# A change to a kernel

A Trainium2 kernel in raw Bass. Each change is traced through the code before it is run; then its result is given, and at the end why.

## The inputs

From the reference program:

~~~python
kernel_name = 'mk_perceiver_d4_seqx_r8_8bc615'
~~~

The reference program's inputs, by name, type and shape:

~~~text
x: float32 [64, 32, 128]
ctx_1024: float32 [64, 257, 128]
mask_BxSxS2_bk1: bool [64, 32, 257]
mask_Bx1xSxS2_bf1: bool [64, 1, 32, 257]
L0_xattn_W_Q: float32 [1024, 128]
L0_xattn_b_Q: float32 [1024]
L0_xattn_W_K: float32 [1024, 128]
L0_xattn_b_K: float32 [1024]
L0_xattn_W_V: float32 [1024, 128]
L0_xattn_b_V: float32 [1024]
L0_xattn_W_out: float32 [128, 1024]
L0_xattn_b_out: float32 [128]
L0_attn_Wq: float32 [128, 1024]
L0_attn_bq: float32 [1024]
L0_attn_Wk: float32 [128, 1024]
L0_attn_bk: float32 [1024]
L0_attn_Wv: float32 [128, 1024]
L0_attn_bv: float32 [1024]
L0_attn_Wo: float32 [1024, 128]
L0_attn_bo: float32 [128]
L0_attn_W1: float32 [128, 512]
L0_attn_b1: float32 [512]
L0_attn_W2: float32 [512, 128]
L0_attn_b2: float32 [128]
L0_attn_g1: float32 [128]
L0_attn_be1: float32 [128]
L0_attn_g2: float32 [128]
L0_attn_be2: float32 [128]
L0_ffn_k0: bool [256, 512]
L0_ffn_k1: bool [512, 512]
L0_ffn_k2: bool [512, 128]
L0_ffn_s0: float32 []
L0_ffn_s1: float32 []
L0_ffn_s2: float32 []
L1_xattn_Wq: float32 [128, 128]
L1_xattn_bq: float32 [128]
L1_xattn_Wk: float32 [128, 128]
L1_xattn_bk: float32 [128]
L1_xattn_Wv: float32 [128, 128]
L1_xattn_bv: float32 [128]
L1_xattn_Wo: float32 [128, 128]
L1_xattn_bo: float32 [128]
L1_attn_norm_w: float32 [128]
L1_attn_norm_b: float32 [128]
L1_attn_qkv_w: float32 [384, 128]
L1_attn_qkv_b: float32 [384]
L1_attn_proj_w: float32 [128, 128]
L1_attn_proj_b: float32 [128]
L1_ffn_Wg: float32 [8, 128, 128]
L1_ffn_Wu: float32 [8, 128, 128]
L1_ffn_Wd: float32 [8, 128, 128]
L1_ffn_Wr: float32 [128, 8]
L1_ffn_temperature: float32 [1]
L2_xattn_Wq: float32 [32, 128]
L2_xattn_bq: float32 [32]
L2_xattn_Wk: float32 [32, 128]
L2_xattn_bk: float32 [32]
L2_xattn_Wv: float32 [128, 128]
L2_xattn_bv: float32 [128]
L2_attn_Wq: float32 [128, 128]
L2_attn_bq: float32 [128]
L2_attn_Wkv_down: float32 [128, 32]
L2_attn_bkv_down: float32 [32]
L2_attn_Wkv_up: float32 [32, 256]
L2_attn_bkv_up: float32 [256]
L2_attn_Wo: float32 [128, 128]
L2_attn_bo: float32 [128]
L2_ffn_Wc: float32 [128, 32, 4]
L2_ffn_bc: float32 [32, 4]
L2_ffn_W1: float32 [32, 4, 128, 32]
L2_ffn_b1: float32 [32, 4, 32]
L2_ffn_W2: float32 [32, 4, 128, 32]
L2_ffn_b2: float32 [32, 4, 128]
L3_xattn_Wq: float32 [128, 128]
L3_xattn_Wk: float32 [128, 8]
L3_xattn_Wv: float32 [128, 8]
L3_xattn_Wp: float32 [128, 128]
L3_xattn_bp: float32 [128]
L3_attn_in_proj_w: float32 [384, 128]
L3_attn_in_proj_b: float32 [384]
L3_attn_out_proj_w: float32 [128, 128]
L3_attn_out_proj_b: float32 [128]
L3_attn_Qp_w: float32 [64, 128]
L3_attn_Qp_b: float32 [64]
L3_attn_Kp_w: float32 [64, 128]
L3_attn_Kp_b: float32 [64]
L3_attn_Vp_w: float32 [128, 128]
L3_attn_Vp_b: float32 [128]
L3_attn_lam: float32 []
L3_attn_ff1_w: float32 [512, 128]
L3_attn_ff1_b: float32 [512]
L3_attn_ff2_w: float32 [128, 512]
L3_attn_ff2_b: float32 [128]
L3_attn_ln1_g: float32 [128]
L3_attn_ln1_b: float32 [128]
L3_attn_ln2_g: float32 [128]
L3_attn_ln2_b: float32 [128]
L3_ffn_gru_w_ih: float32 [3072, 128]
L3_ffn_gru_w_hh: float32 [3072, 1024]
L3_ffn_expr_w: float32 [1024, 128]
L3_ffn_ctx_w: float32 [1024, 128]
L3_ffn_ctx_b: float32 [1024]
L3_ffn_gate_w: float32 [8, 256, 128]
L3_ffn_up_w: float32 [8, 256, 128]
L3_ffn_down_w: float32 [8, 128, 256]
L3_ffn_shared_gate_w: float32 [256, 128]
L3_ffn_shared_up_w: float32 [256, 128]
L3_ffn_shared_down_w: float32 [128, 256]
~~~

## The kernel

This version passes the check below. Parts that the changes do not touch are left out, as marked.

~~~python
from contextlib import ExitStack
import numpy as np
import concourse.bass as bass
from concourse import mybir
F32 = mybir.dt.float32
BF16 = mybir.dt.bfloat16
U8 = mybir.dt.uint8
ALU = mybir.AluOpType
ACT = mybir.ActivationFunctionType
AX = mybir.AxisListType
P = 128
BATCH = 64
SEQ = 32
CTX = 257
NTOK = BATCH * SEQ
NT = NTOK // P
BPT = P // SEQ
H = 16
R4 = 4 * P
# ... lines 20 to 38 left out
    def __init__(self, prog, name, total, unit=1):
        self.prog, self.name, self.key, self.total, self.unit = prog, name, SHARED.get(name, name), total, unit
        self.sem, self.base = prog.counter(name, total * unit)
        self.count = 0
    def up(self):
        self.count += 1
        return self.sem
    def wait_ge(self, e, n):
        assert n <= self.total, (self.name, n, self.total)
        if n > 0 and self.prog.seen.get((id(e), self.key), 0) < self.base + n * self.unit:
            self.prog.seen[id(e), self.key] = self.base + n * self.unit
            e.wait_ge(self.sem, self.base + n * self.unit)
# ... lines 51 to 54 left out
        self.low, self.high, self.stages, self.names = ARENA_LOW, ARENA_HIGH, [], 0
        self.X = self.fixed("X", [P, NTOK])
        self.y = self.fixed("y", [P, NTOK])
        self.yT = self.fixed("yT", [P, NTOK])
# ... lines 59 to 63 left out
        self.banks = ctx.enter_context(nc.psum_tensor("banks", [P, 8 * 512], F32))
        self.bank = [self.banks[:, 512 * n:512 * n + 512] for n in range(8)]
# ... lines 66 to 113 left out
class Stage:
    TURN_BANKS = (0, 1, 2, 3)
    def __init__(self, prog, prefix):
        self.prog, self.nc, self.bank, self.index = prog, prog.nc, prog.bank, len(prog.stages)
# ... lines 118 to 123 left out
    def sb(self, name, shape, dt=F32):
        n = size_of(shape, dt)
        at = self.prog.low + self.used if self.left else self.prog.high - self.used - n
        self.used += n
        assert self.used <= self.prog.high - self.prog.low, (name, self.used)
        return self.prog.place(name, shape, dt, at)
    def sig(self, name, total, unit=1):
        return self.prog.tally(name, total, unit)
# ... lines 132 to 143 left out
    def weights_wait(self, e):
        self.weights_in.wait_ge(e, len(self.loads))
# ... lines 146 to 165 left out
    def norm_dve_rows(self, e):
        for q in self.own_quarters():
            self.prog.norm_rows(e, self.index, q)
# ... lines 169 to 182 left out
    def norm_act_yT(self, e, quarters=range(4)):
        p = self.prog
        for q in quarters:
            self.n_turned.wait_ge(e, q + 1)
            e.copy(p.yT[:, q * 512:(q + 1) * 512], p.bank[self.TURN_BANKS[q]][:, :]).then_inc(self.n_yT.up(), 1)
    def norm_pe(self, e, quarters=range(4)):
        p = self.prog
        p.constants_made.wait_ge(e, 1)
        for q in quarters:
            for r in range(4):
                t = 4 * q + r
                p.rowed.wait_ge(e, NT * self.index + t + 1)
                i = e.transpose(p.bank[self.TURN_BANKS[q]][:, r * P:(r + 1) * P], p.y[:, t * P:(t + 1) * P], p.ident[:, :])
            i.then_inc(self.n_turned.up(), 1)
    def pe_early(self, e):
        self.norm_pe(e, (0, 1, 2))
# ... lines 199 to 204 stand in the diff
    def act(self, e):
        pass
    def dve(self, e):
        pass
    def pool(self, e):
        pass
    def sp_first(self, e):
        pass
    def sp(self, e):
        pass
# ... lines 215 to 238 left out
    def act(self, e):
        self.var.wait_ge(e, self.std.count + 1)
        e.activation(self.rstd[:, :], self.rstd[:, :], ACT.Sqrt).then_inc(self.std.up(), 1)
# ... lines 242 to 254 left out
class SoftmaxCrossAttention(Stage):
    UNITS, AHEAD, RING, G = 2 * BPT, 3, 4, 2 * P
    S_BANK, T_BANK, AV, X_BANK = 1, 5, 7, 0
    def __init__(self, prog, prefix, names, scale, mask, masked_to):
# ... lines 259 to 261 left out
        self.scale, self.mask, self.masked_to = scale, mask, masked_to
        self.ctx_kv, self.ctx_T = prog.a["ctx_1024"], prog.a["ctx_T"]
        two_heads = lambda t: t[:, :].rearrange("p (s d) -> p s d", s=H // 2)
        sb, sig = self.sb, self.sig
        W = H // 2 * P
# ... lines 267 to 274 left out
        self.A, self.M = sb("A", [P, H * P]), sb("M", [P, H * P])
# ... lines 276 to 278 left out
        RING = self.RING
        self.qh = [sb("qh", [P, BPT * H * SEQ]) for _ in range(2)]
        self.p_last = [sb("p_last", [P, BPT * 4]) for _ in range(2)]
        self.p_diag, self.of_batch, self.bo_rows = sb("p_diag", [P, P]), sb("of_batch", [BPT * 4, P]), sb("bo_rows", [P, P])
# ... lines 283 to 290 left out
        self.c, self.g, self.g0 = sb("c", [P, H]), sb("g", [P, H]), sb("g0", [P, H // 4])
        self.r_all = [sb("r_all", [P, BPT * 4]) for _ in range(2)]
# ... lines 293 to 303 left out
        self.folded_q, self.q_ready = sig("folded_q", 4 * NT), sig("q_ready", 4 * NT)
# ... lines 305 to 316 left out
    def pe_early(self, e):
        pass
    def act_early(self, e):
        pass
    def pe(self, e):
        p, bank = self.prog, self.bank
# ... lines 323 to 446 left out
        bank = self.bank
# ... lines 448 to 501 left out
        bank = self.bank
# ... lines 503 to 659 left out
class HeadCrossAttention(Stage):
    X_BANK, T_BANK, AV, RING, PROBS, V_RING = 4, 5, 7, 4, 5, 7
    TURN_BANKS = (0, 1, 7, 3)
    BIG = 2.0 ** 100
    def __init__(self, prog, prefix, mats, biases, scale, mask=None, masked_to=None):
        super().__init__(prog, prefix)
        a, w, sb, sig = prog.a, self.w, self.sb, self.sig
        self.scale, self.mask, self.masked_to, self.biased = scale, mask, masked_to, len(biases) == 4
# ... lines 668 to 681 left out
        self.of_batch, self.p_diag = sb("of_batch", [P, BPT]), sb("p_diag", [P, P])
# ... lines 683 to 697 left out
        G = BATCH
# ... lines 699 to 706 left out
        self.q_mm, self.q_taken, self.q_ready = sig("q_mm", NT), sig("q_taken", NT), sig("q_ready", NT)
# ... lines 708 to 716 left out
        p, bank = self.prog, self.bank
# ... lines 718 to 838 left out
        bank = self.bank
# ... lines 840 to 894 left out
        p, bank = self.prog, self.bank
# ... lines 896 to 1137 left out
class L0Attention(Stage):
    C, DH, ROUNDS = 8, 64, NT // 4
    CHUNK_AT = {2: 0, 3: 1, 4: 2, 5: 3, 6: 4}
    VALUES, TURNS = 2, 3
    TURN_BANKS = (1, 2, 3, 6)
    def __init__(self, prog, prefix):
        super().__init__(prog, prefix)
        w, sb, sig = self.w, self.sb, self.sig
        self.Wq, self.Wk, self.Wv, self.Wo = (self.rows(n, w[n]) for n in ("Wq", "Wk", "Wv", "Wo"))
        self.W1, self.W2 = self.rows("W1", w["W1"]), self.rows("W2", w["W2"])
        self.bq, self.bk, self.b1 = (self.columns(n, w[n]) for n in ("bq", "bk", "b1"))
# ... lines 1149 to 1176 left out
    def pe(self, e):
        self.weights_wait(e)
# ... lines 1179 to 1182 left out
        for r in range(self.ROUNDS):
# ... lines 1184 to 1209 left out
            self.turn_x1(e, r)
# ... lines 1211 to 1216 stand in the diff
    def features(self, e, r, c):
        f = 16 * r + 2 * c
        for t, W in enumerate((self.Wq, self.Wk)):
            self.n_yT.wait_ge(e, r + t + 1 if r == 0 else 4)
            self.feature_ready.wait_ge(e, f + t - (1 if r else 3))
            e.matmul(self.feature_bank(r, c, t)[:, :], W[:, c * P:(c + 1) * P], self.prog.yT[:, r * R4:(r + 1) * R4],
                     start=True, stop=True).then_inc(self.feature_mm.up(), 1)
    def values(self, e, r, s, n):
        self.values_ready.wait_ge(e, 8 * r + 2 * s + n)
        self.x1T_ready.wait_ge(e, r)
        self.n_yT.wait_ge(e, 4)
        e.matmul(self.bank[self.VALUES][:, :], self.prog.yT[:, r * R4 + s * P:r * R4 + (s + 1) * P],
                 self.Wv[:, n * 512:(n + 1) * 512], start=True, stop=True).then_inc(self.value_mm.up(), 1)
    def weights(self, e, r, u):
# ... lines 1231 to 1235 left out
        for q in range(4):
            for b in range(BPT):
                at = slice((4 * j + q) * R4 + s * P + b * SEQ, (4 * j + q) * R4 + s * P + (b + 1) * SEQ)
# ... lines 1239 to 1259 left out
    def project(self, e, r, s, n):
# ... lines 1261 to 1263 left out
        self.n_yT.wait_ge(e, 4)
# ... lines 1265 to 1297 left out
    def act(self, e):
        self.norm_act_std(e)
        self.weights_wait(e)
# ... lines 1301 to 1304 left out
        for r in range(self.ROUNDS):
# ... lines 1306 to 1330 left out
            e.activation(self.x1T[:, :], self.bank[self.VALUES][:, :], ACT.Identity, bias=self.be1_col[:, 0:1],
                         scale=self.g1_col[:, 0:1]).then_inc(self.x1T_ready.up(), 1)
# ... lines 1333 to 1337 left out
            for k in range(4):
                self.w1_mm.wait_ge(e, 4 * r + k + 1)
                e.activation(self.hT[:, k * R4:(k + 1) * R4], self.bank[4 + k][:, :], ACT.Gelu,
# ... lines 1341 to 1346 stand in the diff
        self.onto_mm.wait_ge(e, 4 * r + s - 1)
        e.copy(self.oT[s % 2][:, n * 512:(n + 1) * 512], self.turns_bank(s, n)[:, :]).then_inc(self.oT_ready.up(), 1)
# ... lines 1349 to 1354 left out
    def exp_feature(self, e, r, c, t):
        f, b = 16 * r + 2 * c + t, (self.bq, self.bk)[t]
# ... lines 1357 to 1361 left out
        bank = self.feature_bank(r, c, 1)
        e.activation(bank[:, :], bank[:, :], ACT.Relu, bias=self.bk[:, c:c + 1]).then_inc(self.key_relu.up(), 1)
    def dve(self, e):
# ... lines 1365 to 1368 left out
        self.weights_wait(e)
        for c in range(self.C):
            self.make_features(e, 0, c)
        for r in range(self.ROUNDS):
# ... lines 1373 to 1404 left out
            e.tensor_tensor(four(self.s1), four(self.s1), row4(self.be1_b2), ALU.add)
# ... lines 1406 to 1411 stand in the diff
        self.second_norm(e, self.ROUNDS - 1, 1)
        self.last_add(e)
    def last_add(self, e):
        norm, at = self.norm, lambda u: slice(u * P, (u + 1) * P)
        x = self.prog.X[:, (self.ROUNDS - 1) * R4:self.ROUNDS * R4]
        for u in range(4):
            e.scalar_tensor_tensor(self.s2[:, at(u)], self.s2[:, at(u)], norm.mv[:, 2 * u:2 * u + 1], self.g2[:, :], ALU.subtract, ALU.mult)
# ... lines 1419 to 1462 left out
    def over_sums(self, e, r, u):
        s, j, z = u // 2, u % 2, (u // 2) % 2
        views = [self.bank[6 + odd][:, 0:4 * 65].rearrange("p (h j) -> p h j", h=4) for odd in range(2)]
        at = lambda odd: slice(4 * (2 * j + odd), 4 * (2 * j + odd) + 4)
# ... lines 1467 to 1474 left out
        for odd in range(2):
            e.tensor_tensor(self.o_tok[z][:, :].rearrange("p (j r o d) -> p j o r d", j=2, r=4, o=2)[:, j, odd], views[odd][:, :, 0:self.DH],
                            rec[:, at(odd)].unsqueeze(2).to_broadcast([P, 4, self.DH]), ALU.mult).then_inc(self.o_ready.up(), 1)
    def add_y(self, e, r, s):
        at = slice(s * P, (s + 1) * P)
        self.y_bo_ready.wait_ge(e, r + 1)
        self.onto_mm.wait_ge(e, 4 * r + s + 1)
        e.tensor_tensor(self.s1[:, at], self.bank[self.TURNS][:, 0:P], self.y_bo[r % 2][:, at], ALU.add).then_inc(self.bo_added.up(), 1)
# ... lines 1483 to 1485 left out
    def pool(self, e):
        p = self.prog
        self.weights_wait(e)
        e.tensor_tensor(self.be1_b2[:, :], self.be1[:, :], self.b2[:, :], ALU.add).then_inc(self.be1_b2_ready.up(), 1)
        p.rowed.wait_ge(e, NT * (self.index + 1))
        for r in range(self.ROUNDS):
            at = slice(r * R4, (r + 1) * R4)
# ... lines 1493 to 1495 left out
            x = p.X[:, at].rearrange("p (t d) -> p t d", d=P)
            e.tensor_tensor(x, x, row4(self.be2), ALU.add).then_inc(self.x_offset.up(), 1)
class L0Ffn(Stage):
    FC, ROUNDS, TURN_BANKS, PARTS = 4, NT // 4, (0, 1, 2, 7), 3
    def __init__(self, prog, prefix):
        super().__init__(prog, prefix)
        w, N, FC = self.w, self.ROUNDS, self.FC
        self.raw = [self.rows(f"k{n}", w[f"k{n}"], U8) for n in range(3)]
# ... lines 1504 to 1513 stand in the diff
        self.y_split, self.h_split = self.sig("y_split", N), self.sig("h_split", FC * N)
        self.mm0, self.relu0 = self.sig("ffn_mm0", FC * N), self.sig("ffn_relu0", FC * N)
        self.mm1, self.relu1 = self.sig("ffn_mm1", FC * N), self.sig("ffn_relu1", FC * N)
# ... lines 1517 to 1519 left out
    def split(self, e, x, rest, low):
        e.tensor_tensor(rest, x, self.high(x), ALU.subtract)
        e.drain()
# ... lines 1523 to 1530 stand in the diff
        self.first(e, 2)
        self.third(e, 0)
        self.second(e, 1)
        self.first(e, 3)
        self.third(e, 1)
        self.second(e, 2)
        self.second(e, 3)
        self.third(e, 2)
        self.third(e, 3)
    def first(self, e, r):
        self.signs_ready.wait_ge(e, 1)
        self.y_split.wait_ge(e, r + 1)
        at = slice(r * R4, (r + 1) * R4)
        parts = self.parts(self.prog.yT[:, at], self.y_rest[r % 2][:, :], self.y_low[r % 2][:, :])
        for c in range(self.FC):
            self.n_yT.wait_ge(e, max(r, c % 2) + 1)
            self.relu0.wait_ge(e, self.FC * r + c - 1)
            for n, part in enumerate(parts):
                i = e.matmul(self.bank[c % 2][:, :], self.W[0][:, c * P:(c + 1) * P], part, start=n == 0, stop=n == 2)
            i.then_inc(self.mm0.up(), 1)
    def second(self, e, r):
        FC = self.FC
        self.signs_ready.wait_ge(e, 3)
        self.n_yT.wait_ge(e, 3)
        of = lambda t, k: t[r % 2][:, k * R4:(k + 1) * R4]
        h0 = [self.h[n][0] for n in range(2)]
        for c in range(FC):
            self.relu1.wait_ge(e, FC * r + c - 1)
            for k in range(FC):
                self.h_split.wait_ge(e, FC * r + k + 1)
                for n, part in enumerate(self.parts(of(h0, k), of(self.h_rest, k), of(self.h_low, k))):
                    i = e.matmul(self.bank[2 + c % 2][:, :], self.W[1][:, k * 512 + c * P:k * 512 + (c + 1) * P], part,
                                 start=k == 0 and n == 0, stop=k == FC - 1 and n == 2)
            i.then_inc(self.mm1.up(), 1)
    def third(self, e, r):
        FC, h1 = self.FC, self.h[r % 2][1]
        self.relu1.wait_ge(e, FC * (r + 1))
        self.x_done.wait_ge(e, r - 1)
        for s in range(4):
            for c in range(FC):
# ... lines 1571 to 1579 stand in the diff
        self.norm_act_yT(e, (3,))
        self.relu_first(e, 2)
        self.relu_second(e, 1)
        self.relu_first(e, 3)
        self.relu_second(e, 2)
        self.next_root(e, 0)
        self.next_root(e, 1)
        self.relu_second(e, 3)
        self.next_root(e, 2)
    def relu_first(self, e, r):
        FC, h0 = self.FC, self.h[r % 2][0]
        for c in range(FC):
            self.mm0.wait_ge(e, FC * r + c + 1)
            self.mm1.wait_ge(e, FC * (r - 1))
            self.h_split.wait_ge(e, FC * (r - 1))
            e.activation(h0[:, c * R4:(c + 1) * R4], self.bank[c % 2][:, :], ACT.Relu, scale=self.scales[:, 0:1]).then_inc(self.relu0.up(), 1)
    def relu_second(self, e, r):
        FC, h1 = self.FC, self.h[r % 2][1]
        self.signs_ready.wait_ge(e, 3)
        self.mm2.wait_ge(e, r - 1)
        for c in range(FC):
            self.mm1.wait_ge(e, FC * r + c + 1)
            e.activation(h1[:, c * R4:(c + 1) * R4], self.bank[2 + c % 2][:, :], ACT.Relu, scale=self.scales[:, 1:2]).then_inc(self.relu1.up(), 1)
    def split_rows(self, e, r):
        self.n_yT.wait_ge(e, r + 1)
        self.mm0.wait_ge(e, self.FC * (r - 1))
        self.split(e, self.prog.yT[:, r * R4:(r + 1) * R4], self.y_rest[r % 2][:, :], self.y_low[r % 2][:, :]).then_inc(self.y_split.up(), 1)
    def split_hidden(self, e, r):
        FC = self.FC
        self.mm1.wait_ge(e, FC * (r - 1))
        for c in range(FC):
            at = slice(c * R4, (c + 1) * R4)
            self.relu0.wait_ge(e, FC * r + c + 1)
            self.split(e, self.h[r % 2][0][:, at], self.h_rest[r % 2][:, at], self.h_low[r % 2][:, at]).then_inc(self.h_split.up(), 1)
    def add_x(self, e, r):
        x = self.prog.X[:, r * R4:(r + 1) * R4]
        self.mm2.wait_ge(e, r + 1)
        e.scalar_tensor_tensor(x, self.bank[4 + r % 2][:, :], self.scales[:, 2:3], x, ALU.mult, ALU.add).then_inc(self.x_done.up(), 1)
# ... lines 1618 to 1634 stand in the diff
        self.split_hidden(e, 1)
        self.split_rows(e, 2)
        self.split_hidden(e, 2)
        self.add_x(e, 0)
        self.split_rows(e, 3)
        self.split_hidden(e, 3)
        self.add_x(e, 1)
        self.next_rows(e, 0)
        self.next_rows(e, 1)
        self.add_x(e, 2)
        self.next_rows(e, 2)
        self.add_x(e, 3)
class L1Attention(Stage):
# ... lines 1648 to 1650 left out
        w, sb, sig, N = self.w, self.sb, self.sig, self.GROUPS
# ... lines 1652 to 1668 left out
    def pe_early(self, e):
        pass
    def act_early(self, e):
        pass
    def pe(self, e):
        p, bank, N = self.prog, self.bank, self.GROUPS
        p.constants_made.wait_ge(e, 1)
        self.weights_wait(e)
        for n in range(2):
            e.matmul(bank[7][:, n:n + 1], self.qkvT[:, n * P:(n + 1) * P], self.gb[:, 0:1], start=True, stop=True)
        e.matmul(bank[7][:, P:2 * P], self.gb[:, 0:1].to_broadcast([P, P]), self.qkvT[:, 2 * P:3 * P], start=True, stop=True).then_inc(self.offset_mm.up(), 1)
        self.gained.wait_ge(e, 1)
        for step in range(N + 4):
# ... lines 1682 to 1722 left out
    def act(self, e):
        N = self.GROUPS
        self.again_act(e, 0)
        self.norm_act_std(e)
        self.again_act(e, 1)
        self.offset_ready.wait_ge(e, 1)
        for step in range(N + 4):
            g = step - 3
            if 0 <= g < N:
                self.attended.wait_ge(e, g + 1)
                self.output_done.wait_ge(e, g - 1)
                e.copy(self.oT[g % 2][:, :], self.bank[5][:, :]).then_inc(self.oT_ready.up(), 1)
            g = step - 5
            if 0 <= g < 3:
                self.next_root(e, g)
            g = step - 1
            if 0 <= g < N:
                for n, t in enumerate((self.qT, self.kT)):
                    self.qk_mm.wait_ge(e, 2 * g + n + 1)
                    self.scored.wait_ge(e, g - 1)
                    e.activation(t[g % 2][:, :], self.bank[1 + n][:, :], ACT.Identity, bias=self.bqk[:, n:n + 1]).then_inc(self.qk_ready.up(), 1)
            g = step
            if g < N:
                self.h_turned.wait_ge(e, g + 1)
                self.v_mm.wait_ge(e, g - 1)
                e.copy(self.hT[g % 2][:, :], self.bank[0][:, :]).then_inc(self.hT_ready.up(), 1)
# ... lines 1749 to 1754 left out
    def again_dve(self, e, n):
        p, at = self.prog, self.tiles_again(n)
# ... lines 1757 to 1782 left out
        for step in range(N + 4):
# ... lines 1784 to 1825 left out
class L1Ffn(Stage):
    E, I = 8, 128
# ... lines 1828 to 1830 left out
        w, sb, sig, E = self.w, self.sb, self.sig, self.E
# ... lines 1832 to 1846 left out
    def pe(self, e):
        bank, E, yT = self.bank, self.E, self.prog.yT
        self.weights_wait(e)
        for t in range(NT):
            if t == 12:
                self.norm_pe(e, (3,))
            self.n_yT.wait_ge(e, t // 4 + 1)
            i = e.matmul(bank[6][:, t * E:(t + 1) * E], yT[:, t * P:(t + 1) * P], self.Wr[:, :], start=True, stop=True)
        i.then_inc(self.routed.up(), 1)
        N = E * (NT // 4)
        for n in range(N + 1):
            if n < N:
                r, x, z = n // E, n % E, n % 2
                self.silu.wait_ge(e, n - 1)
                e.matmul(bank[z][:, :], self.Wg[:, x * P:(x + 1) * P], yT[:, r * R4:(r + 1) * R4], start=True, stop=True).then_inc(self.gate_mm.up(), 1)
                self.h_ready.wait_ge(e, n - 1)
                e.matmul(bank[2 + z][:, :], self.Wu[:, x * P:(x + 1) * P], yT[:, r * R4:(r + 1) * R4], start=True, stop=True).then_inc(self.up_mm.up(), 1)
            if n:
                n -= 1
                x, z = n % E, n % 2
                self.h_ready.wait_ge(e, n + 1)
                self.x_done.wait_ge(e, n - 3)
                if self.DOWN[n % 4] == 6:
                    self.inh_ready.wait_ge(e, 1)
                for s in range(4):
                    i = e.matmul(bank[self.DOWN[n % 4]][:, s * P:(s + 1) * P], self.h[z][:, s * P:(s + 1) * P], self.Wd[:, x * P:(x + 1) * P], start=True, stop=True)
                i.then_inc(self.down_mm.up(), 1)
    def act(self, e):
        W = self.wide
        self.norm_act_std(e)
        self.norm_act_yT(e, (3,))
        self.routed.wait_ge(e, 1)
        self.temp_ready.wait_ge(e, 1)
        e.activation(W["inh"][:, :], self.bank[6][:, 0:NT * self.E], ACT.Sigmoid, scale=self.temp[:, 0:1]).then_inc(self.inh_ready.up(), 1)
        self.dist_ready.wait_ge(e, 1)
        e.activation(W["dist"][:, :], W["dist"][:, :], ACT.Abs)
        e.drain()
        e.activation(W["wz"][:, :], W["dist"][:, :], ACT.Exp, scale=-1.0 / 0.1)
        e.activation(W["fb"][:, :], W["dist"][:, :], ACT.Exp, scale=-1.0 / 0.3)
        e.drain().then_inc(self.near_ready.up(), 1)
        for n in range(self.E * (NT // 4)):
            z = n % 2
            self.gate_mm.wait_ge(e, n + 1)
            self.down_mm.wait_ge(e, n - 1)
            e.activation(self.h[z][:, :], self.bank[z][:, :], ACT.Silu).then_inc(self.silu.up(), 1)
            if n == 27:
                for q in range(3):
                    self.next_root(e, q)
    def dve(self, e):
# ... lines 1896 to 1899 left out
        A = {n: t[:, :] for n, t in {**self.wide, **self.small}.items()}
# ... lines 1901 to 1934 left out
        for first in (0, 2):
# ... lines 1936 to 1969 left out
    def add_dve(self, e, n):
# ... lines 1971 to 1979 left out
            self.next_statistics(e, r)
        if r == 3 and 4 <= x < 7:
            self.next_rows(e, x - 4)
class L2CrossAttention(Stage):
    DQ, RING = 32, 6
    def __init__(self, prog, prefix):
        super().__init__(prog, prefix)
        w, sb, sig, DQ = self.w, self.sb, self.sig, self.DQ
        self.ctx_kv = prog.a["ctx_1024"]
        whole = lambda t: t[:, :]
        self.Wq, self.Wk, self.Wv = (self.weight(n, list(w[n].shape), whole, w[n]) for n in ("Wq", "Wk", "Wv"))
        self.bq, self.bk = self.columns("bq", w["bq"], DQ), self.columns("bk", w["bk"], DQ)
        self.bv = self.broadcast_row("bv", w["bv"])
        self.end_of_weights()
        self.A, self.WvT, self.cg, self.g0 = sb("A", [P, P]), sb("WvT", [P, P]), sb("cg", [P, 2]), sb("g0", [P, 1])
        self.bq_all, self.r_all, self.of_batch = sb("bq_all", [DQ, P]), sb("r_all", [P, NT]), sb("of_batch", [P, BPT])
        self.warm = sb("warm", [P, 1])
        self.kv = [sb("kv", [P, BPT * 2 * P]) for _ in range(self.RING)]
        self.kv_last = [sb("kv_last", [BPT, P]) for _ in range(self.RING)]
        two = lambda n, s: [sb(n, s) for _ in range(2)]
        self.zsum = sb("zsum", [P, NT])
        self.kvT, self.qf, self.z, self.z4 = two("kvT", [P, BPT * CTX]), two("qf", [P, P]), two("z", [P, CTX]), two("z4", [P, BPT])
# ... lines 2002 to 2015 stand in the diff
        self.copied.wait_ge(e, 1)
        b = bank[4]
        e.matmul(b[:, 0:P], self.Wq[:, :], self.Wk[:, :], start=True, stop=True)
        e.matmul(b[:, P:P + 1], self.Wk[:, :], self.bq[:, :], start=True, stop=True)
# ... lines 2020 to 2034 stand in the diff
                    continue
                z, k = t % 2, t % self.RING
                kv, kvT, zT = self.kv[k], self.kvT[z], self.zT[z]
                if phase == 0:
                    self.kv_loaded[k].wait_ge(e, 3 * (t // self.RING + 1))
                    for n in range(2):
# ... lines 2041 to 2044 left out
                                                kv[:, (c * BPT + 2 * n + r) * P:(c * BPT + 2 * n + r + 1) * P], p.ident[:, :])
# ... lines 2046 to 2051 stand in the diff
                    self.context_act.wait_ge(e, t + 1)
                    self.context_dve.wait_ge(e, t + 1)
# ... lines 2054 to 2074 left out
                if phase == 4:
                    self.U_ready.wait_ge(e, t + 1)
                    self.UT_ready.wait_ge(e, t)
                    e.transpose(bank[6][:, 0:P], self.U[z][:, :], p.ident[:, :]).then_inc(self.U_turned.up(), 1)
                if phase == 5:
# ... lines 2080 to 2092 stand in the diff
                    continue
                z = t % 2
                if phase == 0:
                    self.context_turned.wait_ge(e, 2 * t + 2)
                    self.scored.wait_ge(e, t - 1)
                    e.copy(self.kvT[z][:, :].rearrange("p (b s) -> p b s", b=BPT)[:, 2:4, 0:2 * P],
# ... lines 2099 to 2104 stand in the diff
                if phase == 3:
                    self.attended.wait_ge(e, t + 1)
                    self.U_turned.wait_ge(e, t - 1)
                    e.copy(self.U[z][:, :], self.bank[5][:, 0:P]).then_inc(self.U_ready.up(), 1)
                if phase == 4:
                    self.U_turned.wait_ge(e, t + 1)
                    self.output_done.wait_ge(e, t - 1)
                    e.copy(self.UT[z][:, :], self.bank[6][:, 0:P]).then_inc(self.UT_ready.up(), 1)
            if step == NT:
                self.next_root(e, 0)
                self.next_root(e, 1)
# ... lines 2116 to 2138 stand in the diff
                    continue
                z = t % 2
                T = self.kvT[z][:, :].rearrange("p (b s) -> p b s", b=BPT)
                if phase == 0:
                    self.context_turned.wait_ge(e, 2 * t + 1)
                    self.scored.wait_ge(e, t - 1)
                    e.tensor_copy(T[:, 0:2, 0:2 * P], bank[0][:, :].rearrange("p (b s) -> p b s", b=2)).then_inc(self.context_dve.up(), 1)
# ... lines 2146 to 2151 stand in the diff
                    self.z_turned.wait_ge(e, t - 1)
                    e.tensor_scalar(self.z4[z][:, :], self.of_batch[:, :], self.z[z][:, 2 * P:CTX], None, ALU.mult).then_inc(self.z4_ready.up(), 1)
# ... lines 2154 to 2164 left out
            t = step - 7
# ... lines 2166 to 2168 left out
            if step == NT + 1:
                self.next_rows(e, 0)
            if step == NT + 2:
# ... lines 2172 to 2177 stand in the diff
            self.bv_added.wait_ge(e, t + 1)
            e.tensor_tensor(x, x, self.t1[t % 2][:, :], ALU.add).then_inc(self.x_added.up(), 1)
    def sp(self, e):
        self.prog.closed.wait_ge(e, 4 * self.index)
        for t in range(NT):
            k = t % self.RING
            self.attended.wait_ge(e, t - self.RING + 1)
# ... lines 2185 to 2189 left out
class TurnedHeads:
    def __init__(self, stage, jobs, turn_banks, out_banks, scale, buffers, rows):
        sb, sig = stage.sb, stage.sig
        self.bank, self.turn_banks, self.out_banks, self.scale, self.ident = stage.bank, turn_banks, out_banks, scale, stage.prog.ident
# ... lines 2194 to 2227 left out
    def softmax_act(self, e, j):
        s = self.s[j % len(self.s)]
        self.s_ready.wait_ge(e, j + 1)
        e.activation(s[:, :], s[:, :], ACT.Exp, scale=self.scale).then_inc(self.s_exped.up(), 1)
    def turn_pe(self, e, j):
        bank, s = self.bank[self.turn_banks[j % len(self.turn_banks)]], self.s[j % len(self.s)]
# ... lines 2234 to 2243 left out
        bank, pT = self.bank[self.out_banks[j % len(self.out_banks)]], self.pT[j % 2]
# ... lines 2245 to 2255 left out
        bank, sm = self.bank[self.out_banks[j % len(self.out_banks)]], self.sum[j % 2]
# ... lines 2257 to 2263 left out
        sb, sig = stage.sb, stage.sig
# ... lines 2265 to 2293 left out
        bank, kh = self.bank[self.score_banks[j % 2]], self.kh[j % 2]
# ... lines 2295 to 2303 left out
        z, bank = j % 2, self.bank[self.score_banks[j % 2]]
# ... lines 2305 to 2316 left out
class L2Attention(Stage):
    DL, RING, PHASES, TURN = 32, 8, 12, 7.5
    def __init__(self, prog, prefix):
        super().__init__(prog, prefix)
        w, sb, sig, DL, RING = self.w, self.sb, self.sig, self.DL, self.RING
# ... lines 2322 to 2351 left out
        for step in range(NT + self.PHASES - 1):
# ... lines 2353 to 2356 left out
    def pe(self, e):
        p, bank, attn = self.prog, self.bank, self.attn
# ... lines 2359 to 2363 left out
        for t, phase, r in self.each((self.TURN, 10, 8, 5, 2, 7, 0)):
            yT = p.yT[:, t * P:(t + 1) * P]
# ... lines 2366 to 2402 left out
    def act(self, e):
        attn = self.attn
        self.norm_act_std(e)
        self.norm_act_yT(e, (3,))
        for t, phase, r in self.each((self.TURN, 3, 4, 6, 7)):
            if phase == 4:
                self.k_ready.wait_ge(e, t + 1)
                attn.mask_act(e, t, self.k[r][:, :])
            if phase == 6:
                attn.softmax_act(e, t)
            if phase == 3:
                self.own_mm.wait_ge(e, t + 1)
                attn.applied.wait_ge(e, t - self.RING + 1)
                e.copy(self.own_v[r][:, :], self.bank[2][:, :]).then_inc(self.own_ready.up(), 1)
            if phase == self.TURN:
                attn.turn_act(e, t)
            if phase == 7:
                self.gate_mm.wait_ge(e, t + 1)
                e.activation(self.gate[r][:, :], self.bank[1][:, 3 * P:4 * P], ACT.Tanh, scale=0.5).then_inc(self.gate_ready.up(), 1)
        for q in range(3):
            self.next_root(e, q)
    def dve(self, e):
        p, bank, attn = self.prog, self.bank, self.attn
        halves = lambda t, n: t[:, :].rearrange("p (g two j) -> p g two j", two=2, j=4)[:, :, n]
        bq = lambda t: t[:, :].rearrange("p (b q) -> p b q", q=SEQ)
# ... lines 2428 to 2491 left out
    def rotary(self, e, t, b, ts, bs, bank):
        bq = lambda t: t.rearrange("p (b q) -> p b q", q=SEQ)
# ... lines 2494 to 2519 left out
        sb, sig = stage.sb, stage.sig
        self.banks = stage.prog.banks
# ... lines 2522 to 2565 left out
class L3Attention(Stage):
    R, TOP, ROUNDS, W34 = 64, 6, NT // 4, SEQ + 2
    TURN_BANKS = (0, 1, 5, 6)
# ... lines 2569 to 2571 left out
        w, sb, sig, R, N = self.w, self.sb, self.sig, self.R, self.ROUNDS
# ... lines 2573 to 2661 left out
    def values(self, e, r):
        yT = lambda s: self.prog.yT[:, r * R4 + s * P:r * R4 + (s + 1) * P]
# ... lines 2664 to 2702 left out
    def sparse_output(self, e, r):
        self.spT_ready.wait_ge(e, r + 1)
        self.V_ready.wait_ge(e, r + 1)
        for s in range(4):
            at = slice(s * P, (s + 1) * P)
            i = e.matmul(self.bank[self.SPARSE][:, at], self.spT[:, at], self.V2[:, at], start=True, stop=True)
        i.then_inc(self.sparse_out.up(), 1)
    def dense_output(self, e, r):
        self.s2_ready.wait_ge(e, r)
        for s in range(4):
            at = slice(s * P, (s + 1) * P)
# ... lines 2714 to 2717 left out
        bank, attn, N = self.bank, self.attn, self.ROUNDS
# ... lines 2719 to 2782 left out
        p, bank, attn, N = self.prog, self.bank, self.attn, self.ROUNDS
# ... lines 2784 to 2841 left out
        norm, at = self.norm, lambda u: slice(u * P, (u + 1) * P)
# ... lines 2843 to 2943 left out
        w, sb, sig, E, ES, PAIRS = self.w, self.sb, self.sig, self.E, self.ES, self.PAIRS
# ... lines 2945 to 2966 left out
        for step in range(count + last):
# ... lines 2968 to 2972 left out
        p, bank = self.prog, self.bank
# ... lines 2974 to 3025 left out
        for _ in range(times):
# ... lines 3027 to 3046 left out
    def act(self, e):
        bank = self.bank
        self.norm_act_std(e)
        self.norm_act_yT(e, (3,))
        self.weights_wait(e)
        for g, phase in self.staggered(4, (2, 1), 2):
            if phase == 1:
                self.pick_turned.wait_ge(e, g + 1)
                self.gather_mm.wait_ge(e, g - 1)
                e.copy(self.pick_tok[g % 2][:, :], bank[1][:, :]).then_inc(self.pick_tok_ready.up(), 1)
            if phase == 2:
                self.gather_mm.wait_ge(e, g + 1)
                for b in (1, 2, 3):
                    i = e.copy(self.gathered(g, b), bank[2 + b][:, :].rearrange("p (s x) -> p x s", s=4))
                i.then_inc(self.G_act.up(), 1)
        for n in range(self.PAIRS):
            self.inner_mm.wait_ge(e, n + 1)
            self.expert_mm.wait_ge(e, n - 3)
            for k in range(2):
                at = slice(k * BATCH, (k + 1) * BATCH)
                i = e.activation(self.inner[n % 4][:, at], bank[n % 2][:, at], ACT.Relu, bias=self.b1[:, 2 * n + k:2 * n + k + 1])
            i.then_inc(self.inner_ready.up(), 1)
        for t in range(NT):
            self.R_turned.wait_ge(e, t + 1)
            self.spread_mm.wait_ge(e, t - 3)
            e.copy(self.rb[t % 4][:, :], bank[t % 2][:, :]).then_inc(self.rb_ready.up(), 1)
            if t == 11:
                self.next_root(e, 0)
                self.next_root(e, 1)
            if t == 14:
                self.next_root(e, 2)
    def dve(self, e):
        bank, X = self.bank, self.prog.X
# ... lines 3080 to 3111 left out
class L3Ffn(Stage):
    E, F, HID, HALF, Q, GROUP = 8, 256, 8 * P, 512, 256, 8
    BANK_R, BANK_HN, BANK_XN, BANK_ZA, BANK_ZB, BANK_TA, BANK_TB, BANK_GR = range(8)
    TILES = [(r, 8) for r in range(4)] + [(r, x) for r in range(4) for x in range(8)]
    def __init__(self, prog, prefix, out):
        super().__init__(prog, prefix)
        w, sb, sig, E, HID, HALF, F = self.w, self.sb, self.sig, self.E, self.HID, self.HALF, self.F
# ... lines 3119 to 3133 left out
        self.W = [t[:, :].rearrange("p (c g) -> p c g", c=E) for t in (Wr, Wz, Wn)]
# ... lines 3135 to 3137 left out
        self.gate, self.up, self.down = (sb(n, [P, NX * F]) for n in ("gateT", "upT", "downT"))
# ... lines 3139 to 3159 left out
        S = SEQ
        self.xn_mm, self.r_mm, self.hn_mm, self.za_mm, self.zb_mm = (sig(n, S) for n in ("xn_mm", "r_mm", "hn_mm", "za_mm", "zb_mm"))
        self.ha_turned, self.hb_turned, self.hT_ready, self.h_ready = sig("ha_turned", S), sig("hb_turned", S + 1), sig("hT_ready", 2 * S + 2), sig("h_ready", 2 * S + 2)
        self.r_ready, self.n_ready, self.z_ready, self.t1_ready, self.t_ready = (sig(n, k * S) for n, k in (("r_ready", 1), ("n_ready", 1), ("z_ready", 2), ("t1_ready", 1), ("t_ready", 1)))
        self.rb_ready, self.ex_mm, self.gr_mm, self.pr_ready, self.sq_ready, self.expr_summed, self.dv_ready = (
            sig(n, k * S) for n, k in (("rb_ready", 1), ("ex_mm", 1), ("gr_mm", 1), ("pr_ready", 1), ("sq_ready", 2), ("expr_summed", 2), ("dv_ready", 1)))
        G = SEQ // self.GROUP
# ... lines 3167 to 3179 left out
    def norm_act_yT(self, e, quarters=range(4)):
        p = self.prog
        by_time = p.yT[:, :].rearrange("p (t b) -> p b t", b=BATCH)
        for q in quarters:
            self.n_turned.wait_ge(e, q + 1)
            e.copy(by_time[:, 16 * q:16 * q + 16], p.bank[q][:, :].rearrange("p (b t) -> p b t", t=SEQ)).then_inc(self.n_yT.up(), 1)
# ... lines 3186 to 3202 left out
    def pe(self, e):
        p, bank, E = self.prog, self.bank, self.E
        p.constants_made.wait_ge(e, 1)
        self.of_row_made.wait_ge(e, 1)
        for t in range(NT):
            if t == 12:
                self.norm_pe(e, (3,))
            i = e.matmul(bank[4][:, BPT * t:BPT * (t + 1)], p.y[:, t * P:(t + 1) * P], self.of_row[:, :], start=True, stop=True)
        i.then_inc(self.mean_mm.up(), 1)
        self.weights_wait(e)
        self.mean_ready.wait_ge(e, 1)
        for hf in range(2):
            i = e.matmul(bank[5][hf * BATCH:(hf + 1) * BATCH, :], self.mean[:, :], self.ctxT[:, hf * self.HALF:(hf + 1) * self.HALF],
                         start=True, stop=True, tile_position=(0, hf * BATCH))
        i.then_inc(self.h0_mm.up(), 1)
        self.n_yT.wait_ge(e, 4)
        self.h_ready.wait_ge(e, 2)
        for i in range(SEQ):
            self.step_pe(e, i)
        TB = bank[self.BANK_TB]
        self.h_ready.wait_ge(e, 2 * SEQ + 2)
        self.z_ready.wait_ge(e, 2 * SEQ)
        for c in range(4):
            t = e.transpose(TB[:, c * P:(c + 1) * P], self.hb[:, c * P:(c + 1) * P], p.ident[:, :])
        t.then_inc(self.hb_turned.up(), 1)
        self.routing_pe(e, SEQ - 1)
        self.moe_pe(e)
# ... lines 3230 to 3282 left out
    def routing_pe(self, e, slot):
        TA, GR, HALF = self.bank[self.BANK_TA], self.bank[self.BANK_GR], self.HALF
# ... lines 3285 to 3299 left out
        p, bank, E, Q = self.prog, self.bank, self.E, self.Q
# ... lines 3301 to 3339 left out
        A = {n: t[:, :] for n, t in {**self.nm, **self.sm}.items()}
# ... lines 3341 to 3361 left out
        p, bank, E, HALF, Q = self.prog, self.bank, self.E, self.HALF, self.Q
# ... lines 3363 to 3401 left out
    def gram_lengths(self, e, g):
        wide = lambda t: t[:, :].rearrange("p (m f) -> p m f", f=self.E)
        M = 4 * self.GROUP
        G = wide(self.gram)[:, g * M:(g + 1) * M]
# ... lines 3406 to 3455 left out
        at, E, GR = slice(4 * slot, 4 * slot + 4), self.E, self.bank[self.BANK_GR]
# ... lines 3457 to 3469 left out
    def pool_early(self, e):
        e.memset(self.of_row[:, :], 0.0)
        e.drain()
        for b in range(BPT):
            e.memset(self.of_row[b * SEQ:(b + 1) * SEQ, b:b + 1], 1.0)
        e.drain().then_inc(self.of_row_made.up(), 1)
# ... lines 3476 to 3484 left out
        A = {n: t[:, :].rearrange("p (t e) -> p t e", e=E) for n, t in self.nm.items()}
# ... lines 3486 to 3503 left out
        E, bank = self.E, self.bank
        A = {n: t[:, :] for n, t in {**self.nm, **self.sm}.items()}
# ... lines 3506 to 3611 left out
        yT = self.prog.yT[:, r * R4:(r + 1) * R4]
# ... lines 3613 to 3642 left out
def laid_out(inputs):
# ... lines 3644 to 3668 left out
    G = f["gru_w_hh"].shape[1]
# ... lines 3670 to 3711 left out
        prog = Program(nc, ctx, a)
        make_stages(prog, out)
        stages, closed = prog.stages, prog.closed
        for s, after in zip(stages, stages[1:]):
# ... lines 3716 to 3777 left out
~~~

## The check

Each version is built for the chip and then run in the instruction-level simulator with its race detector on. The run must end, and the outputs must be finite and agree with the reference within bounds. A version can fail by a data race, a semaphore race, a deadlock, NaN or inf, wrong values, a read of memory that it has not written, or a refusal by the build. The simulator fills memory that was never written with NaN and refuses most reads of bytes that still belong to an earlier tile.

## Change 1, to the kernel above

~~~diff
--- before.py
+++ after.py
@@ -199,6 +199,12 @@
     def act_early(self, e):
         self.norm_act_yT(e, (0, 1, 2))
     def pool_early(self, e):
+        pass
+    def pe_ahead(self, e):
+        pass
+    def act_ahead(self, e):
+        pass
+    def dve_ahead(self, e):
         pass
     def pe(self, e):
         pass
@@ -1211,6 +1217,8 @@
             self.hidden(e, r)
             if more:
                 self.features(e, r + 1, 7)
+            else:
+                self.prog.stages[self.index + 1].pe_ahead(e)
             self.outward(e, r)
     def feature_bank(self, r, c, t):
         return self.bank[t if r or c % 2 == 0 else 4 + t]
@@ -1341,6 +1349,7 @@
                              bias=self.b1[:, k:k + 1]).then_inc(self.gelu_ready.up(), 1)
             if more:
                 self.exp_features(e, r + 1, 7)
+        self.prog.stages[self.index + 1].act_ahead(e)
         self.norm.act(e)
     def take_turned(self, e, r, s, n):
         self.o_turned.wait_ge(e, 8 * r + 2 * s + n + 1)
@@ -1406,6 +1415,8 @@
             e.drain()
             if more:
                 self.make_features(e, r + 1, 7)
+            else:
+                self.prog.stages[self.index + 1].dve_ahead(e)
             self.w2_mm.wait_ge(e, r + 1)
             e.tensor_tensor(self.s2[:, :], self.bank[self.TURNS][:, :], self.s1[:, :], ALU.add).then_inc(self.s2_ready.up(), 1)
             e.drain()
@@ -1504,10 +1515,11 @@
         self.scales = self.sb("scales", [P, 3])
         for n in range(3):
             self.more(self.scales[:, n:n + 1], w[f"s{n}"].partition_broadcast(P))
+        self.W = [self.sb(f"W{n}", [P, c * wd], dt) for n, c, wd, dt in ((0, 2, 512, BF16), (1, 4, 512, BF16), (2, 4, 128, F32))]
+        self.y_rest, self.y_low = [self.sb("y_rest", [P, R4]) for _ in range(2)], [self.sb("y_low", [P, R4], BF16) for _ in range(2)]
+        h_first = self.sb("h0", [P, FC * R4])
         self.end_of_weights()
-        self.W = [self.sb(f"W{n}", [P, c * wd], dt) for n, c, wd, dt in ((0, 2, 512, BF16), (1, 4, 512, BF16), (2, 4, 128, F32))]
-        self.h = [[self.sb(f"h{n}", [P, FC * R4]) for n in range(2)] for _ in range(2)]
-        self.y_rest, self.y_low = [self.sb("y_rest", [P, R4]) for _ in range(2)], [self.sb("y_low", [P, R4], BF16) for _ in range(2)]
+        self.h = [[h_first, self.sb("h1", [P, FC * R4])], [self.sb(f"h{n}", [P, FC * R4]) for n in range(2)]]
         self.h_rest, self.h_low = [self.sb("h_rest", [P, FC * R4]) for _ in range(2)], [self.sb("h_low", [P, FC * R4], BF16) for _ in range(2)]
         self.norm_signals()
         self.signs_ready = self.sig("signs_ready", 3)
@@ -1523,8 +1535,12 @@
         return e.tensor_tensor(low, rest, self.high(rest), ALU.subtract)
     def parts(self, x, rest, low):
         return self.high(x), self.high(rest), low
+    def pe_ahead(self, e):
+        self.norm_pe(e, (0, 1))
+    def pe_early(self, e):
+        self.norm_pe(e, (2,))
+        self.first(e, 0)
     def pe(self, e):
-        self.first(e, 0)
         self.first(e, 1)
         self.second(e, 0)
         self.norm_pe(e, (3,))
@@ -1571,9 +1587,13 @@
                 i = e.matmul(self.bank[4 + r % 2][:, s * P:(s + 1) * P], h1[:, c * R4 + s * P:c * R4 + (s + 1) * P],
                              self.W[2][:, c * P:(c + 1) * P], start=c == 0, stop=c == FC - 1)
         i.then_inc(self.mm2.up(), 1)
-    def act(self, e):
+    def act_ahead(self, e):
+        self.norm_act_yT(e, (0, 1))
+    def act_early(self, e):
         self.weights_wait(e)
         self.relu_first(e, 0)
+        self.norm_act_yT(e, (2,))
+    def act(self, e):
         self.norm_act_std(e)
         self.relu_first(e, 1)
         self.relu_second(e, 0)
@@ -1618,17 +1638,18 @@
         e.drain()
         if r < 3:
             self.next_statistics(e, r)
-    def dve(self, e):
+    def dve_ahead(self, e):
         self.weights_wait(e)
         e.tensor_scalar(self.W[0][:, :], self.raw[0][:, :], 2.0, -1.0, ALU.mult, ALU.add)
         e.drain()
         e.tensor_tensor(self.W[0][:, 0:512], self.W[0][:, 0:512], self.W[0][:, 512:1024], ALU.subtract).then_inc(self.signs_ready.up(), 1)
-        self.split_rows(e, 0)
         e.tensor_scalar(self.scales[:, 1:3], self.scales[:, 1:3], 2.0, None, ALU.mult).then_inc(self.signs_ready.up(), 1)
         for n in range(1, 3):
             e.tensor_scalar(self.W[n][:, :], self.raw[n][:, :], 2.0, -1.0, ALU.mult, ALU.add)
         e.drain().then_inc(self.signs_ready.up(), 1)
+        self.split_rows(e, 0)
         self.split_rows(e, 1)
+    def dve(self, e):
         self.norm_dve_statistics(e)
         self.split_hidden(e, 0)
         self.norm_dve_rows(e)
@@ -2002,14 +2023,14 @@
         self.zT, self.zT_last = two("zT", [P, 2 * P]), two("zT_last", [BPT, P])
         self.U, self.UT, self.t1 = two("U", [P, P]), two("UT", [P, P]), two("t1", [P, P])
         self.norm_signals()
-        self.copied, self.folded, self.fold_ready = sig("bias_copied", 1), sig("folded", 2), sig("fold_ready", 2)
+        self.copied, self.folded, self.fold_ready = sig("bias_copied", 1), sig("folded", 1), sig("fold_ready", 1)
         self.kv_loaded = [sig(f"kv_loaded_{n}", 3 * len(range(n, NT, self.RING)), 16) for n in range(self.RING)]
         self.context_turned, self.context_dve, self.context_act = sig("context_turned", 2 * NT), sig("context_dve", NT), sig("context_act", NT)
         self.q_mm, self.q_ready, self.scored, self.z_ready, self.z4_ready = (sig(n, NT) for n in ("q_mm", "q_ready", "scored", "z_ready", "z4_ready"))
         self.z_turned, self.zT_ready, self.attended, self.U_ready = (sig(n, NT) for n in ("z_turned", "zT_ready", "attended", "U_ready"))
         self.U_turned, self.UT_ready, self.output_done, self.bv_added, self.x_added = (
             sig(n, NT) for n in ("U_turned", "UT_ready", "output_done", "bo_added", "x_added"))
-    def pe(self, e):
+    def pe_early(self, e):
         p, bank = self.prog, self.bank
         p.constants_made.wait_ge(e, 1)
         self.weights_wait(e)
@@ -2020,15 +2041,14 @@
         e.matmul(b[:, P + 1:P + 2], self.Wq[:, :], self.bk[:, :], start=True, stop=True)
         e.matmul(b[:, P + 2:P + 3], self.bq_all[:, :], self.bk[:, :], start=True, stop=True)
         e.transpose(b[:, 2 * P:3 * P], self.Wv[:, :], p.ident[:, :]).then_inc(self.folded.up(), 1)
+        self.norm_pe(e, (0, 1, 2))
+    def pe(self, e):
+        p, bank = self.prog, self.bank
         self.fold_ready.wait_ge(e, 1)
-        for t in range(NT):
-            if t == 12:
+        self.n_yT.wait_ge(e, 3)
+        for step in range(NT + 5):
+            if step == 4:
                 self.norm_pe(e, (3,))
-            self.n_yT.wait_ge(e, t // 4 + 1)
-            i = e.matmul(bank[5][:, t:t + 1], p.yT[:, t * P:(t + 1) * P], self.cg[:, 1:2], start=True, stop=True)
-        i.then_inc(self.folded.up(), 1)
-        self.fold_ready.wait_ge(e, 2)
-        for step in range(NT + 5):
             for phase in (5, 4, 3, 2, 1, 0):
                 t = step - phase
                 if not 0 <= t < NT:
@@ -2046,6 +2066,8 @@
                         i.then_inc(self.context_turned.up(), 1)
                     self.q_ready.wait_ge(e, t)
                     e.transpose(bank[2][:, P:P + BPT], self.kv_last[k][:, :], p.ident[0:BPT, 0:BPT])
+                    self.n_yT.wait_ge(e, 4 if t > 11 else 3)
+                    e.matmul(bank[2][:, P + BPT:P + BPT + 1], p.yT[:, t * P:(t + 1) * P], self.cg[:, 1:2], start=True, stop=True)
                     e.matmul(bank[2][:, 0:P], self.A[:, :], p.yT[:, t * P:(t + 1) * P], start=True, stop=True).then_inc(self.q_mm.up(), 1)
                 if phase == 1:
                     self.q_ready.wait_ge(e, t + 1)
@@ -2080,13 +2102,20 @@
                     self.UT_ready.wait_ge(e, t + 1)
                     self.bv_added.wait_ge(e, t)
                     e.matmul(bank[7][:, 0:P], self.UT[z][:, :], self.WvT[:, :], start=True, stop=True).then_inc(self.output_done.up(), 1)
+    def act_early(self, e):
+        b = self.bank[4]
+        self.folded.wait_ge(e, 1)
+        for out, at in ((self.A, slice(0, P)), (self.WvT, slice(2 * P, 3 * P)), (self.cg, slice(P, P + 2)), (self.g0, slice(P + 2, P + 3))):
+            e.copy(out[:, :], b[:, at])
+        e.drain().then_inc(self.fold_ready.up(), 1)
+        self.norm_act_yT(e, (0, 1, 2))
     def act(self, e):
         scale = self.DQ ** -0.5
         e.activation(self.warm[:, :], self.prog.ones[:, 0:1], ACT.Sqrt)
         self.norm_act_std(e)
-        self.norm_act_yT(e, (3,))
-        self.fold_ready.wait_ge(e, 2)
         for step in range(NT + 5):
+            if step == 4:
+                self.norm_act_yT(e, (3,))
             for phase in (4, 3, 1, 0):
                 t = step - phase
                 if not 0 <= t < NT:
@@ -2099,6 +2128,7 @@
                            self.bank[1][:, :].rearrange("p (b s) -> p b s", b=2)).then_inc(self.context_act.up(), 1)
                 if phase == 1:
                     self.scored.wait_ge(e, t + 1)
+                    self.q_ready.wait_ge(e, t + 1)
                     self.z_turned.wait_ge(e, t - 1)
                     e.activation(self.z[z][:, :], self.bank[3][:, 0:CTX], ACT.Sigmoid, bias=self.r_all[:, t:t + 1], scale=scale,
                                  accum_out=self.zsum[:, t:t + 1]).then_inc(self.z_ready.up(), 1)
@@ -2116,23 +2146,12 @@
         self.next_root(e, 2)
     def dve(self, e):
         bank, scale = self.bank, self.DQ ** -0.5
-        self.weights_wait(e)
-        e.tensor_copy(self.bq_all[:, :], self.bq[:, 0:1].to_broadcast([self.DQ, P])).then_inc(self.copied.up(), 1)
         self.norm_dve_statistics(e)
-        e.memset(self.of_batch[:, :], 0.0)
-        e.drain()
-        for b in range(BPT):
-            e.memset(self.of_batch[b * SEQ:(b + 1) * SEQ, b:b + 1], 1.0)
-        self.norm_dve_rows(e)
-        self.folded.wait_ge(e, 1)
-        e.tensor_copy(self.A[:, :], bank[4][:, 0:P])
-        e.tensor_copy(self.cg[:, :], bank[4][:, P:P + 2])
-        e.tensor_copy(self.g0[:, :], bank[4][:, P + 2:P + 3])
-        e.tensor_copy(self.WvT[:, :], bank[4][:, 2 * P:3 * P])
-        e.drain().then_inc(self.fold_ready.up(), 1)
-        self.folded.wait_ge(e, 2)
-        e.tensor_scalar(self.r_all[:, :], bank[5][:, 0:NT], self.g0[:, 0:1], scale, ALU.add, ALU.mult).then_inc(self.fold_ready.up(), 1)
+        self.copied.wait_ge(e, 1)
+        self.fold_ready.wait_ge(e, 1)
         for step in range(NT + 5):
+            if step == 1:
+                self.norm_dve_rows(e)
             for phase in (5, 2, 1, 0):
                 t = step - phase
                 if not 0 <= t < NT:
@@ -2146,6 +2165,7 @@
                     self.q_mm.wait_ge(e, t + 1)
                     e.tensor_copy(T[:, :, 2 * P], bank[2][:, P:P + BPT])
                     e.tensor_scalar(self.qf[z][:, :], bank[2][:, 0:P], self.cg[:, 0:1], None, ALU.add)
+                    e.tensor_scalar(self.r_all[:, t:t + 1], bank[2][:, P + BPT:P + BPT + 1], self.g0[:, 0:1], scale, ALU.add, ALU.mult)
                     e.drain().then_inc(self.q_ready.up(), 1)
                 if phase == 1:
                     self.z_ready.wait_ge(e, t + 1)
@@ -2172,6 +2192,14 @@
                 self.next_rows(e, 1)
             if step == NT + 4:
                 self.next_rows(e, 2)
+    def pool_early(self, e):
+        self.weights_wait(e)
+        e.memset(self.of_batch[:, :], 0.0)
+        e.drain()
+        for b in range(BPT):
+            e.memset(self.of_batch[b * SEQ:(b + 1) * SEQ, b:b + 1], 1.0)
+        e.tensor_copy(self.bq_all[:, :], self.bq[:, 0:1].to_broadcast([self.DQ, P]))
+        e.drain().then_inc(self.copied.up(), 1)
     def pool(self, e):
         for t in range(NT):
             x = self.prog.X[:, t * P:(t + 1) * P]
~~~

### Trace

1. The diff in order.
- `Stage`: empty `pe_ahead`, `act_ahead`, `dve_ahead`.
- `L0Attention.pe`: round 3 calls the next stage's `pe_ahead` between `hidden` and `outward`. `act` calls `act_ahead` after its rounds, before `self.norm.act(e)`. `dve` calls `dve_ahead` in round 3 before the `w2_mm` wait.
- `L0Ffn.__init__`: `W`, `y_rest`, `y_low` and `h_first` are placed before `end_of_weights()`.
- `L0Ffn` PE: turns of quarters 0 and 1 (banks 0, 1) go ahead; quarter 2 (bank 2) and `first(e, 0)` go early.
- `L0Ffn` ACT: copies to `yT` ahead; `relu_first(e, 0)` and quarter 2 early.
- `L0Ffn` DVE: sign weights, `scales`, `split_rows` 0 and 1 ahead.
- `L2CrossAttention` signals: `folded` and `fold_ready` go from 2 to 1.
- Its PE: the fold in bank 4 goes early; the bank 5 loop goes; `norm_pe(e, (3,))` moves to step 4; a new column `bank[2][:, P + BPT]`.
- Its ACT: fold copies early; quarter 3 copied at step 4; a new `q_ready` wait.
- Its DVE: fold copies and masks removed, own rows at step 1, `r_all` one column per tile.
- Its Pool: `pool_early` makes `of_batch` and `bq_all`.

2. Do the three ahead hooks wait in a circle? PE `pe_ahead` waits for `rowed` of tiles 0 to 7. ACT `act_ahead` needs `n_turned` 1 and 2. DVE `split_rows` needs `n_yT` 1 and 2. ACT reaches its hook after the Gelu of round 3, fed by `hidden`, which PE issues before its hook. `outward` comes after and feeds only the later `w2_mm` wait. The calls that make rows 0 to 7 stand in left-out lines; the printed lines show no cycle.

3. Are banks 0 and 1 free at `pe_ahead`? `feature_bank` puts round 3 features there. Their use precedes the attention products and `hidden` in round 3; the exact waits are left out. The new quarter 2 turn uses bank 2, last read by ACT for `x1T`, before the Gelu that feeds `outward`. No printed line contradicts this.

4. Does `first(e, 0)` overwrite an uncopied turn? c=0 waits `n_yT` 1 for bank 0, c=1 waits `n_yT` 2 for bank 1; c=2 waits `relu0` 1, c=3 waits `relu0` 2. ACT issues `relu_first(e, 0)` before the quarter 2 copy, and PE issues turn 2 before `first`, so neither waits for the other's later work. `second(e, 0)` writes bank 2 after `self.n_yT.wait_ge(e, 3)`. This closes.

5. Who writes what the early `L0Ffn` code reads? DVE waits for weights, makes `W[0]` (drain between the two writes), increments `signs_ready` to 1, 2, 3, then splits. PE waits `signs_ready` 1 and `y_split` 1. The buffers `W`, `y_rest`, `y_low` and `h_first` all stand before `end_of_weights()`; `h[1][0]` is first written in `act`. ACT reads `scales[:, 0:1]` while DVE doubles only columns 1 and 2. Whether that call refuses the larger region rests on left-out lines.

6. `L2CrossAttention` early fold. Pool waits for weights, writes `bq_all`, drains, increments `copied`; PE waits `copied` 1. ACT waits `folded` 1, copies bank 4 to `A`, `WvT`, `cg`, `g0`, drains, increments `fold_ready`; PE and DVE wait for it. Pool touches only SBUF, which is legal. Could bank 4 still be read by `L1Ffn` adds? `x_done.wait_ge(e, n - 3)` at n=31 gives 28; `h_ready` 32 may cover add 28, but `DOWN` and the DVE order are left out, so this stays undecided.

7. New column in bank 2. PE at tile t waits `q_ready` t and `n_yT` 3 (4 from t=12), writes column 132 and then columns 0 to 127 with `q_mm`. DVE waits `q_mm` t+1, writes `r_all[:, t]`, drains, increments `q_ready`. ACT now waits `q_ready` t+1 before using the bias. This closes.

8. Quarter 3 turn. The class has only `DQ, RING = 32, 6`, directly followed by `__init__`, so `TURN_BANKS` is the base `(0, 1, 2, 3)`: quarter 3 goes to all 512 columns of bank 3. ACT phase 1 reads `self.bank[3][:, 0:CTX]`, so the scores live in bank 3 as well. Before, PE finished this turn and saw `n_yT` 4 before the step loop. That wait now reads `4 if t > 11 else 3`.

9. Is the turn at step 4 ordered behind the score reads? At step 3 PE issues scores of t=2 into bank 3, then phase 0 of t=3 with `q_ready` 3, which DVE gives for tile 2 before that score exists. At step 4, ahead of every phase, `norm_pe(e, (3,))` waits `constants_made` and `rowed` for tiles 12 to 15. DVE gives those in its step 1, long before. ACT reads score 2 in its own step 3 and then increments `z_ready` to 3. `norm_pe` has no `z_ready` wait. Could step 3 phase 0 imply it? Its bank 0 and 1 reuse concerns contexts up to tile 2, which ACT copies in its step 2, before that sigmoid. A wait for context 3, `context_act` 4, would cover the read, but PE meets it in phase 1 of step 4, after the turns. So the transposes may write bank 3 while ACT reads columns 0 to 256.

10. Is the turned quarter protected until ACT copies it? PE continues at step 4 with phase 1, t=3: `context_act` 4 and `context_dve` 4 come from step 3 of ACT and DVE. The guard for a score buffer is a `z_ready` of tile 2, also ACT step 3. ACT copies bank 3 to `yT` only at the start of its step 4, after `n_turned` 4. None of these implies `n_yT` 4; the first printed wait for 4 is at t=12. Score 3 can thus overwrite columns 0 to 256 of the turns during or before the copy. Lines 2054 to 2074 are unchanged and partly hidden, but cannot order step 9's turn, which is issued before them.

11. Does the hardware order it? The Trainium skill's PSUM page says two engines on the same bank and quadrant at once collide, and nothing arbitrates. Engines order only through semaphores.

12. Weighing. The L0 hand-over closes where printed. Bank 3 in `L2CrossAttention` has two unordered pairs: the ACT sigmoid of tile 2 against the PE turns, and the ACT `yT` copy against score 3. Wrong `yT` values could follow, but a race detector should meet the unordered bank accesses first. The forecast is a data race.

Verdict before the run: it fails with a data race (chance of passing: 5 in 100).

### Result

The version failed with a data race.

~~~text
PsumBankConflict: PSUM bank conflict (core 0): Activation READ(banks) and the earlier PE WRITE(banks) both use PSUM bank 3, partitions 0-31, and nothing orders them: the earlier instruction is PE instruction #7010 and engine Activation is only synchronized with PE instructions through #6995.
Prior Instruction I-9766 :  PE Matmult wait:S[norm_rowed]>=112 out=[dt.float32@banks_set+1920:[[4096, 128], [1, 128]]] in=[dt.float32@ident_4_52_set:[[128, 128], [1, 128]], dt.float32@y_2_50_set+1920:[[2048, 128], [1, 128]]] start_tensor_calc=True stop_tensor_calc=True is_transpose=True tile_size=(128, 128) tile_position=(0, 0)  update:S[norm_turned]++1
Current Instruction I-22126 : ACT Activation wait:S[z_turned]>=1 out=[dt.float32@z_296_344_set:[[257, 128], [1, 257]], dt.float32@zsum_291_339_set+2:[[16, 128], [1, 1]]] in=[dt.float32@banks_set+1536:[[4096, 128], [1, 257]], dt.float32@r_all_276_324_set+2:[[16, 128], [1, 1]], 0.1767766952966369, 0] func=ActivationFunctionType.Sigmoid  update:S[z_ready]++1
~~~

## Trying a fix

Step 9 found this: the prior PE transpose (`norm_rowed` 112, `banks_set+1920`) is quarter 3's last turn; the current ACT Sigmoid reads tile 2's scores in bank 3. Bank 7 cures steps 9 and 10: it is first printed at step 5, behind `UT_ready` 1, which follows the quarter's copy.

~~~diff
--- before.py
+++ after.py
@@ -2004,4 +2004,5 @@
 class L2CrossAttention(Stage):
     DQ, RING = 32, 6
+    TURN_BANKS = (0, 1, 2, 7)
     def __init__(self, prog, prefix):
         super().__init__(prog, prefix)
~~~

PE and ACT both take the bank from `TURN_BANKS`, so quarter 3 leaves the score bank. Its `rowed` waits follow the earlier DVE work, and ACT copies it before giving `UT_ready` 1, for which the first output waits. No count or space changes. The left-out lines 2054 to 2074 could use bank 7, and a later fault of the new `r_all` column or the early fold may still be hidden; both seem unlikely. Chance of passing: 87 in 100.

The patched version passed the check.

The run confirms that no access in the simulated run conflicts with the turns in bank 7; the patched version was not run on a chip. The patch cures the fault and adds no wait. It gives up nothing of the change: quarter 3 still turns at step 4. That lines 2054 to 2074 leave bank 7 alone was taken as likely, and the pass agrees.

## Why change 1 failed

The rule is the message's own, and it is also in the Trainium skill's PSUM page: accesses by two engines to one bank and quadrant need an order. Before the change the turns stood ahead of the step loop, and PE's `n_yT` wait for 4 came before any score.

A chip would be harmed: overlap raises `PSUM_COLLISION`, and the first three turns can overwrite unread scores.

The trace in hindsight. The forecast was right, and step 9 decided it, with the very pair in the message. The last transpose lies beside the 257 columns read, but in the same bank. Step 10's second pair, the `yT` copy against score 3, is not in the message. Its reason that the turn is issued before lines 2054 to 2074 holds only from step 4 on: those lines of the loop also run in earlier steps, ahead of the turn. The message shows that they give no order there either. The patched version lacks it: the turn is in bank 7, and that bank's first output waits for `UT_ready` 1, which ACT gives after the `yT` copy. Steps 2, 3, 5 and 6 rested partly on left-out lines (the row calls, the bank waits, `end_of_weights`, the `DOWN` order). The patched version keeps those edits, so the check found no fault there; that settles nothing about the chip.

To carry over. When a transpose or other PSUM write is moved from ahead of a loop into it, look up the bank it uses, inherited defaults included. Then find a wait on the writing engine that covers the last read by the loop, and one that holds the bank's next writer until the result is copied.
